# Setup and first-chunk schedule of the attention phase: sequence projection order and banks, value-unit splitting moved partly into the first chunk, and a per-chunk maximum

A Trainium2 kernel in raw Bass, reviewed for correctness before it was run.

## The reference

~~~python
import numpy as np
import jax
import jax.numpy as jnp
def _softmax(x, axis=-1):
    return jax.nn.softmax(x, axis=axis)
def _gelu(x):
    return jax.nn.gelu(x, approximate=True)
def _silu(x):
    return jax.nn.silu(x)
def _sigmoid(x):
    return jax.nn.sigmoid(x)
def _layernorm(x, axis=-1, eps=1e-05):
    m = jnp.mean(x, axis=axis, keepdims=True)
    v = jnp.var(x, axis=axis, keepdims=True)
    return (x - m) / jnp.sqrt(v + eps)
def _scatter_add(tgt, idx, src, axis=0):
    return tgt.at[idx].add(src)
def _segment_sum(src, seg, n):
    return jax.ops.segment_sum(src, seg, n)
kernel_name = 'mk_adj_ffn_d1_adj_r2_3ee162'
def setup_inputs(seed: int=0):
    np.random.seed(seed)
    _w = jnp.asarray
    def _rec_inputs():
        import jax
        import jax.numpy as jnp
        _gk = jax.random.key(seed)
        x = -0.0002928 + 1 * jax.random.normal(jax.random.fold_in(_gk, 1), (2048, 512), jnp.float32)
        _w = (1.0 + jnp.arange(2048, dtype=jnp.float32)) ** (-0.5)
        _w = _w / _w.mean()
        _pij = jnp.clip(0.00390625 * _w[:, None] * _w[None, :], 0.0, 1.0)
        _a = jax.random.uniform(jax.random.fold_in(_gk, 2), (2048, 2048)) < _pij
        _af = _a.astype(jnp.float32)
        adj = _af
        return (x, adj)
    x, adj = _rec_inputs()
    def _L0_gnn_setup():
        import jax, jax.numpy as jnp
        import numpy as np
        N = 2048
        D_IN = 512
        H = 16
        DH = D_IN // H
        ALPHA = 0.2
        MASK_VAL = -65500.0
        key = jax.random.key(seed)
        ks = jax.random.split(key, 7)
        x = jax.random.normal(ks[0], (N, D_IN), dtype=jnp.float32)
        adj = jax.random.randint(ks[1], (N, N), 0, 2).astype(jnp.float32)
        s = 1.0 / np.sqrt(D_IN)
        W_seq = jax.random.normal(ks[2], (D_IN, D_IN), dtype=jnp.float32) * s
        a1 = jax.random.normal(ks[3], (DH,), dtype=jnp.float32) / np.sqrt(DH)
        a2 = jax.random.normal(ks[4], (DH,), dtype=jnp.float32) / np.sqrt(DH)
        W_out = jax.random.normal(ks[5], (D_IN, D_IN), dtype=jnp.float32) * s
        b_out = jax.random.normal(ks[6], (D_IN,), dtype=jnp.float32) * 0.01
        return {'x': x, 'adj': adj, 'W_seq': W_seq, 'a1': a1, 'a2': a2, 'W_out': W_out, 'b_out': b_out}
    _L0_gnn_all = _L0_gnn_setup()
    _L0_gnn_in = {k: v for k, v in _L0_gnn_all.items() if k in ('W_seq', 'a1', 'a2', 'W_out', 'b_out')}
    del _L0_gnn_all
    def _L0_ffn_setup():
        import jax, jax.numpy as jnp
        import numpy as np
        B, S, D = (4, 1024, 512)
        E, H, K = (8, 1024, 2)
        key = jax.random.key(seed)
        k_x, k_g, k1, k2, k3 = jax.random.split(key, 5)
        x = jax.random.normal(k_x, (B, S, D), dtype=jnp.float32)
        Wg = jax.random.normal(k_g, (E, D), dtype=jnp.float32) * 0.02
        W1 = jax.random.normal(k1, (E, H, D), dtype=jnp.float32) * 0.02
        W2 = jax.random.normal(k2, (E, H, D), dtype=jnp.float32) * 0.02
        W3 = jax.random.normal(k3, (E, D, H), dtype=jnp.float32) * 0.02
        return {'x': x, 'Wg': Wg, 'W1': W1, 'W2': W2, 'W3': W3}
    _L0_ffn_all = _L0_ffn_setup()
    _L0_ffn_in = {k: v for k, v in _L0_ffn_all.items() if k in ('Wg', 'W1', 'W2', 'W3')}
    del _L0_ffn_all
    return {'x': x, 'adj': adj, 'L0_gnn_W_seq': _L0_gnn_in['W_seq'], 'L0_gnn_a1': _L0_gnn_in['a1'], 'L0_gnn_a2': _L0_gnn_in['a2'], 'L0_gnn_W_out': _L0_gnn_in['W_out'], 'L0_gnn_b_out': _L0_gnn_in['b_out'], 'L0_ffn_Wg': _L0_ffn_in['Wg'], 'L0_ffn_W1': _L0_ffn_in['W1'], 'L0_ffn_W2': _L0_ffn_in['W2'], 'L0_ffn_W3': _L0_ffn_in['W3']}
def reference(x, adj, L0_gnn_W_seq, L0_gnn_a1, L0_gnn_a2, L0_gnn_W_out, L0_gnn_b_out, L0_ffn_Wg, L0_ffn_W1, L0_ffn_W2, L0_ffn_W3):
    import jax
    import jax.numpy as jnp
    def _L0_gnn_ref(x, adj, W_seq, a1, a2, W_out, b_out):
        import jax, jax.numpy as jnp
        import numpy as np
        N = 2048
        D_IN = 512
        H = 16
        DH = D_IN // H
        ALPHA = 0.2
        MASK_VAL = -65500.0
        seq = (x @ W_seq).reshape(N, H, DH)
        score1 = jnp.einsum('nhd,d->hn', seq, a1)
        score2 = jnp.einsum('nhd,d->hn', seq, a2)
        scores = score1[:, :, None] + score2[:, None, :]
        scores = jax.nn.leaky_relu(scores, negative_slope=ALPHA)
        scores = scores + (1.0 - adj)[None, :, :] * MASK_VAL
        attn = jax.nn.softmax(scores, axis=-1)
        hidden = jnp.einsum('hij,jhd->ihd', attn, seq).reshape(N, D_IN)
        hidden = hidden @ W_out + b_out
        return jax.nn.elu(hidden)
    def _L0_ffn_ref(x, Wg, W1, W2, W3):
        import jax, jax.numpy as jnp
        import numpy as np
        B, S, D = (4, 1024, 512)
        E, H, K = (8, 1024, 2)
        scores = jnp.einsum('bsd,ed->bse', x, Wg)
        topk_scores, topk_idx = jax.lax.top_k(scores, K)
        topk_probs = jax.nn.softmax(topk_scores, axis=-1)
        gating = jnp.sum(jax.nn.one_hot(topk_idx, E, dtype=x.dtype) * topk_probs[..., None], axis=-2)
        h1 = jnp.einsum('bsd,ehd->bseh', x, W1)
        h2 = jnp.einsum('bsd,ehd->bseh', x, W2)
        hidden = jax.nn.silu(h1) * h2
        expert_out = jnp.einsum('bseh,edh->bsed', hidden, W3)
        y = jnp.einsum('bse,bsed->bsd', gating, expert_out)
        return y
    x = x + _L0_gnn_ref(_layernorm(x, axis=-1), adj, L0_gnn_W_seq, L0_gnn_a1, L0_gnn_a2, L0_gnn_W_out, L0_gnn_b_out)
    x = x + _L0_ffn_ref(_layernorm(x, axis=-1)[None], L0_ffn_Wg, L0_ffn_W1, L0_ffn_W2, L0_ffn_W3)[0]
    return x
_drawn_inputs = setup_inputs
def setup_inputs(seed=0):
    import zlib
    import numpy as np
    out = dict(_drawn_inputs(seed))
    spreads = {}
    factors = {'L0_gnn_b_out': 6.431}
    for name, (base, spread) in spreads.items():
        noise = np.random.default_rng([zlib.crc32(name.encode()), seed]).standard_normal(out[name].shape)
        drawn = base * np.exp(spread * noise) if base else spread * noise
        out[name] = jnp.asarray(drawn.astype(out[name].dtype))
    for name, factor in factors.items():
        out[name] = (out[name] * factor).astype(out[name].dtype)
    return out
~~~

## The kernel before

This version passed the check below.

Parts that the change does not touch are left out, as marked.

~~~python
import concourse.bass as bass
from concourse import mybir
from contextlib import ExitStack
F32 = mybir.dt.float32
F32R = mybir.dt.float32r
F8 = mybir.dt.float8e5
U8 = mybir.dt.uint8
BF16 = mybir.dt.bfloat16
I32 = mybir.dt.int32
ALU = mybir.AluOpType
ACT = mybir.ActivationFunctionType
AX = mybir.AxisListType
P = 128
N, D = 2048, 512
H, DH = 16, 32
E, HID = 8, 1024
KT = D // P
NT = N // P
CH = 512
NC = N // CH
TPC = CH // P
Q = DH + 1
Q2 = 2 * Q
PARTS = 3
EPS = 1e-5
BIG = float(2 ** 60)
HG = 4
NG = H // HG
UT = 4
UPG = NT // UT
BJ = 4
NB = NT // BJ
SLOTS = NB * H
RING = 8
ON_ACT = 3
ONE8 = 0x3C
AVS = 5
TILE_BYTES = 6 * D * 4
XT_REST = (KT * N + KT * D - TPC * D - KT * D - D) * 4 - TILE_BYTES
SETUP_AT = (TILE_BYTES + XT_REST + 2 * UT * HG * Q2 * 4 + 2 * NT * H * 4 + 2 * NT * CH
            + NT * H * PARTS * Q2 * 2 + 4 * NT * H * 4)
UN = E * HID // P
GH = 2
GPE = HID // P // GH
GROUPS = UN // GH
WU = 2 * KT * P + D
def build(nc, x, adjT, W_seq, a1, a2, W_out, b_out, WgT, ffn_w, out):
    ctx = ExitStack()
    with ctx:
        def keep(name, shape, dt, where=None):
            return (where or ctx).enter_context(nc.sbuf_tensor(name, shape, dt))
        def sem(name):
            return ctx.enter_context(nc.semaphore(name))
        s1_rows = nc.dram_tensor("s1_rows", [NC * H, CH], F32, kind="Internal").ap()
        x2_dram = nc.dram_tensor("x2_dram", [NT - TPC, P, D], F32, kind="Internal").ap()
        xh_dram = nc.dram_tensor("xh_dram", [NC - 1, P, KT, CH], F32, kind="Internal").ap()
        xl_dram = nc.dram_tensor("xl_dram", [NC - 1, P, KT, CH], F32, kind="Internal").ap()
# ... lines 58 to 65 left out
        bank = [ctx.enter_context(nc.psum_tensor(f"bank{i}", [P, 512], F32)) for i in range(8)]
# ... lines 67 to 80 left out
        A = ExitStack()
# ... lines 82 to 87 left out
        keep("rest_of_xT", [P, XT_REST], U8, A)
        uvf = keep("uvf", [P, 2, UT, HG, Q2], F32, A)
        col_B = keep("col_B", [P, NT, H], F32, A)
        col_D = keep("col_D", [P, NT, H], F32, A)
        adj = keep("adj", [P, NT, CH], F8, A)
        adj_next = keep("adj_next", [P, NT, CH], F8, A)
        X0 = ExitStack()
        xall = keep("xall", [P, NT, D], F32, X0)
        wtmp = keep("wtmp", [P, KT * H, DH], F32, X0)
        a_rows = keep("a_rows", [P, 2, DH], F32, X0)
        X0.close()
        uv = keep("uv", [P, NT, H, PARTS * Q2], BF16, A)
        s2_big = keep("s2_big", [P, NT, H], F32, A)
        s2_neg = keep("s2_neg", [P, NT, H], F32, A)
        row_a = keep("row_a", [P, NT, H], F32, A)
        row_c = keep("row_c", [P, NT, H], F32, A)
        s1_bc = keep("s1_bc", [P, HG, CH], F32, A)
        mask = keep("mask", [P, RING, BJ, CH], F8, A)
        sums = keep("sums", [P, TPC, HG, Q2], F32, A)
        av = keep("av", [P, 2, TPC, HG, Q], F32, A)
        rden = keep("rden", [P, TPC, HG], F32, A)
        empty = keep("empty", [P, CH], U8, A)
        A.close()
        X2 = ExitStack()
        keep("below", [P, SETUP_AT], U8, X2)
        w12 = keep("w12", [P, KT, 2 * H], F32, X2)
        s21T = keep("s21T", [2 * H, N], F32, X2)
        gmax = keep("gmax", [H, 1], F32, X2)
        gdiag = keep("gdiag", [H, H], F32, X2)
        gcol = keep("gcol", [P, H], F32, X2)
        y_col = keep("y_col", [P, NT, H], F32, X2)
        ylo = keep("ylo", [P, NT, H], F32, X2)
        s2c = keep("s2c", [P, NT, H], F32, X2)
        bst0 = keep("bst0", [P, NT, 6], F32, X2)
        mv0 = keep("mv0", [P, NT, 2], F32, X2)
        rs0 = keep("rs0", [P, 4, NT], F32, X2)
        X2.close()
        B = ctx
        w_raw = keep("w_raw", [P, 2, WU], F32, B)
        w_hi, w_lo = [keep("w_hi0", [P, GH, WU], F32R, B)], [keep("w_lo0", [P, GH, WU], F32R, B)]
        X3 = ExitStack()
        z4 = keep("z4", [P, TPC, D], F32, X3)
        ez4 = keep("ez4", [P, TPC, D], F32, X3)
        xn4 = keep("xn4", [P, TPC, D], F32, X3)
        X3.close()
        w_hi.append(keep("w_hi1", [P, GH, WU], F32R, B))
        w_lo.append(keep("w_lo1", [P, GH, WU], F32R, B))
        h_hi = keep("h_hi", [P, 2, GH, CH], F32R, B)
        h_lo = keep("h_lo", [P, 2, GH, CH], F32R, B)
        act_s = keep("act_s", [P, GH, CH], F32, B)
        act_g = keep("act_g", [P, GH, CH], F32, B)
        XH = [keep(f"XH{c}", [P, KT, CH], F32R, B) for c in range(NC)]
        XL = [keep(f"XL{c}", [P, KT, CH], F32R, B) for c in range(NC)]
# ... lines 141 to 167 left out
        su_sT = sem("su_sT")
        su_sTc = sem("su_sTc")
        su_cols = sem("su_cols")
        su_g = sem("su_g")
        seq_ready = sem("seq_ready")
        seq_used = sem("seq_used")
        hi_ready = sem("hi_ready")
        rest_ready = sem("rest_ready")
        mid_ready = sem("mid_ready")
        uv_ready = sem("uv_ready")
        held = sem("held")
        relu_ready = sem("relu_ready")
# ... lines 180 to 226 left out
        Z_ALL, X_ALL, N_ALL, C_ALL = 2, 5, 4, 6
        TR, PR = bank[6], bank[7]
        C_LAST, T_LAST = NC - 1, NT - TPC
        HIDDEN_DONE = C_ALL * NG * NC
        LAST_VAR = 4 * TPC + 1
        V32 = lambda ap: ap.bitcast(I32)
        TAKE = {NB * h + NB - 1 + 6: h for h in range(H)}
        AV_DONE = [-(-NT * (p + 1) // AVS) - 1 for p in range(NT)]
        TAKE_AV = {t + 6: p for p, t in enumerate(AV_DONE)}
        COMBINE = {NB * HG * (g + 1) - 1 + 7: g for g in range(NG)}
        TR1 = {8: 0, 9: 1, 16: 2, 17: 3}
        HIDT = {14: 0, 15: 1, 22: 2, 23: 3}
        PROJ = {24 + 8 * k: k for k in range(TPC)}
        TOK_Z = {30 + 8 * k: k for k in range(TPC)}
        TOK_EXP = {31 + 8 * k: k for k in range(TPC)}
        TOK_X = {32 + 8 * k: k for k in range(TPC)}
        TOK_N = {34 + 8 * k: k for k in range(TPC)}
        TR2 = {35 + 8 * k: k for k in range(TPC)}
        TOK_HL = {min(41 + 8 * k, SLOTS - 1): k for k in range(TPC)}
        DEGREES = 58
        MAKE_AT = {n: (NT // AVS) * (n - UPG) + (n - UPG) * (NT % AVS) // AVS + 1 for n in range(UPG, UPG * NG)}
        SEQ = {at - 6: n for n, at in MAKE_AT.items()}
        MAKE = {at: n for n, at in MAKE_AT.items()}
        HI = REST = {at + 1: n for n, at in MAKE_AT.items()}
        MID = LOW = {at + 2: n for n, at in MAKE_AT.items()}
        def seq_bank(n):
            return bank[(2, 3, 6, 4)[n]] if n < UPG else bank[6 + n % 2]
        def unit(n):
            g, q = n // UPG, n % UPG
            return slice(UT * q, UT * (q + 1)), slice(HG * g, HG * (g + 1))
        block = ctx.enter_context(nc.Block())
        SU_VAR, SU_XN, SU_DIAG, SU_COLS, SU_W12 = [0] * 4, [0] * NT, [0], [0], [0]
        GATE_EXP = 13
        SU = [0]
        def setup_vector(dve):
            def step(ins, wait=None):
                ins.then_inc(su_dve, 1)
                SU[0] += 1
                return SU[0]
            def settle():
                dve.wait_ge(su_dve, SU[0])
            for q in range(4):
                dve.wait_ge(x_in[q], 16)
                ts = range(4 * q, 4 * q + 4)
                for t in ts:
                    step(nc.vector.bn_stats(bst0[:, t, :], xall[:, t, :]))
                settle()
                for t in ts:
                    step(nc.vector.bn_aggr(mv0[:, t, :], bst0[:, t, :]))
                settle()
                qs = slice(4 * q, 4 * q + 4)
                SU_VAR[q] = step(nc.vector.tensor_scalar(rs0[:, 0, qs], mv0[:, qs, 1], EPS, None, ALU.add))
                dve.wait_ge(su_pool, 5 + q)
                newton(dve, rs0[:, 0, qs], rs0[:, 1, qs], rs0[:, 2, qs], step, settle)
                settle()
                for t in ts:
                    SU_XN[t] = step(nc.vector.tensor_scalar(xall[:, t, :], xall[:, t, :], mv0[:, t, 0:1],
                                                            rs0[:, 1, t:t + 1], ALU.subtract, ALU.mult))
                if q == 0:
                    score_weights(dve, step, settle)
            dve.wait_ge(su_sTc, NC)
            step(nc.vector.reduce_max(gmax[:], s21T[0:H, :], axis=AX.X))
            settle()
            SU_DIAG[0] = step(nc.vector.tensor_scalar(gdiag[:], ident[0:H, 0:H], gmax[:, 0:1], None, ALU.mult))
            dve.wait_ge(su_g, 1)
            step(nc.vector.tensor_copy(gcol[:], bank[1][:, 0:H]))
            settle()
            gb = gcol[:].unsqueeze(1).broadcast_to([P, NT, H])
            cols = bank[0][:].rearrange("p (t s) -> p t s", t=NT)
            dve.wait_ge(su_cols, 1)
            step(nc.vector.tensor_tensor(s2c[:], cols[:, :, 0:H], gb, ALU.subtract))
            step(nc.vector.tensor_tensor(y_col[:], cols[:, :, H:2 * H], gb, ALU.add))
            step(nc.vector.tensor_scalar(s2_big[:], cols[:, :, 0:H], BIG, None, ALU.mult))
            step(nc.vector.tensor_scalar(s2_neg[:], cols[:, :, 0:H], -1.0, None, ALU.mult))
            settle()
            step(nc.vector.tensor_scalar(ylo[:], y_col[:], 0.0, None, ALU.min))
            settle()
            SU_COLS[0] = step(nc.vector.tensor_scalar(y_col[:], y_col[:], 0.0, None, ALU.max))
        def score_weights(dve, step, settle):
            dve.wait_ge(w_in, 64)
            wv = w_seq[:].rearrange("p k (h d) -> p (k h) d", d=DH)
            for s in range(2):
                settle()
                step(nc.vector.tensor_tensor(wtmp[:], wv, a_rows[:, 1 - s, :].unsqueeze(1).broadcast_to([P, KT * H, DH]),
                                             ALU.mult))
                settle()
                step(nc.vector.tensor_reduce(w12[:, :, s * H:(s + 1) * H],
                                             wtmp[:].rearrange("p (k h) d -> p k h d", k=KT),
                                             axis=AX.X, op=ALU.add))
            step(nc.vector.tensor_copy(wg_hi[:], wg[:]))
            settle()
            step(nc.vector.tensor_tensor(wg_lo[:], wg[:], wg_hi[:].bitcast(F32), ALU.subtract))
            SU_W12[0] = SU[0]
        def newton(dve, v, y, t, step, settle):
            step(nc.vector.tensor_tensor(t, y, y, ALU.mult))
            settle()
            step(nc.vector.tensor_tensor(t, t, v, ALU.mult))
            settle()
            step(nc.vector.tensor_scalar(t, t, -0.5, 1.5, ALU.mult, ALU.add))
            settle()
            step(nc.vector.tensor_tensor(y, y, t, ALU.mult))
        @block.vector
        def _(dve):
            dve.wait_ge(const_ok, 1)
            setup_vector(dve)
            def uv_make(n):
                ts, hs = unit(n)
                if n == 0:
                    dve.wait_ge(su_act, 4)
                if n >= 2:
                    dve.wait_ge(uv_ready, n - 1)
                dve.wait_ge(seq_ready, n + 1)
                u = uvf[:, n % 2]
                sv = seq_bank(n)[:].rearrange("p (t h d) -> p t h d", t=UT, h=HG)
                for s, f in ((0, col_B), (1, col_D)):
                    nc.vector.tensor_copy(u[:, :, :, s * Q + DH], f[:, ts, hs])
                    last = nc.vector.tensor_tensor(u[:, :, :, s * Q:s * Q + DH], sv,
                                                   f[:, ts, hs].unsqueeze(3).broadcast_to([P, UT, HG, DH]), ALU.mult)
                last.then_inc(seq_used, 1)
            def uv_rest(n, low):
                part = uv[:, unit(n)[0], unit(n)[1], :]
                k = 1 if low else 0
                dve.wait_ge(mid_ready if low else hi_ready, n + 1)
                out_ = part[:, :, :, 2 * Q2:] if low else uvf[:, n % 2]
                nc.vector.tensor_tensor(out_, uvf[:, n % 2], part[:, :, :, k * Q2:(k + 1) * Q2],
                                        ALU.subtract).then_inc(uv_ready if low else rest_ready, 1)
            def fix_adj(c):
                dve.wait_ge(deg_ready, c + 1)
                nc.vector.tensor_scalar(empty[:], PR[:], 0.0, float(ONE8), ALU.is_equal, ALU.mult).then_inc(empty_ready, 1)
                if not isinstance(c, int):
                    dve.wait_ge(av_ready, NT * c)
                dve.wait_ge(empty_ready, c + 1)
                for q in range(4):
                    js = slice(4 * q, 4 * q + 4)
                    nc.vector.tensor_tensor(V32(adj[:, js, :]), V32(adj_next[:, js, :]),
                                            V32(empty[:]).unsqueeze(1).broadcast_to([P, 4, CH // 4]),
                                            ALU.bitwise_or).then_inc(adj_ok, 1)
                dve.wait_ge(adj_ok, 4 * (c + 1))
# ... lines 365 to 375 left out
            def take_sums(c, h):
                dve.wait_ge(batch_done, NB * (H * c + h + 1) + RING)
                for q in range(2):
                    last = nc.vector.tensor_reduce(
# ... lines 380 to 383 left out
            def take_av(c, p):
                g, t = p // TPC, p % TPC
                dve.wait_ge(av_ready, NT * c + p + 1)
                nc.vector.tensor_reduce(
                    av[:, g % 2, t],
                    bank[4 + p % 2][:, 0:HG * PARTS * Q].rearrange("p (h r q) -> p h q r", h=HG, r=PARTS),
                    axis=AX.X, op=ALU.add).then_inc(av_free, 1)
            def combine(c, g):
                n = C_ALL * (NG * c + g)
                a, u, v = av[:, g % 2], sums[:, :, :, 0:Q], sums[:, :, :, Q:Q2]
                ra, rc = (f[:, bass.ds(TPC * c, TPC), HG * g:HG * (g + 1)].unsqueeze(3).broadcast_to([P, TPC, HG, Q])
                          for f in (row_a, row_c))
                dve.wait_ge(sums_free, HG * (NG * c + g + 1) + 2)
                dve.sem_inc(held, 1)
                nc.vector.tensor_tensor(a, a, v, ALU.subtract).then_inc(comb, 1)
# ... lines 399 to 406 left out
                dve.wait_ge(tok_tr1, TPC * c + 1)
                nc.vector.tensor_tensor(hid[:, :, D // NG * g:D // NG * (g + 1)].rearrange("p t (h d) -> p t h d", d=DH),
                                        a[:, :, :, 0:DH], rden[:].unsqueeze(3).broadcast_to([P, TPC, HG, DH]),
                                        ALU.mult).then_inc(comb, 1)
# ... lines 411 to 444 left out
            def chunk(c):
                first = isinstance(c, int)
                T = TPC * (c - 1)
                fix_adj(c)
                for n in range(SLOTS):
                    masks(c, n)
                    if n + SLOTS in TAKE and not first:
                        take_sums(c - 1, TAKE[n + SLOTS])
                    if n in TAKE:
                        take_sums(c, TAKE[n])
                    if n in TAKE_AV:
                        take_av(c, TAKE_AV[n])
                    if n + SLOTS in COMBINE and not first:
                        combine(c - 1, COMBINE[n + SLOTS])
                    if n in COMBINE:
                        combine(c, COMBINE[n])
                    if not first:
                        if n in TOK_Z:
                            token_z(T + TOK_Z[n])
                        if n in TOK_X:
                            token_x(T + TOK_X[n])
                        if n in TOK_N:
                            token_norm(T + TOK_N[n])
                        if n in TOK_HL:
                            token_low(T + TOK_HL[n])
                    else:
                        if n in MAKE:
                            uv_make(MAKE[n])
                        if n in REST:
                            uv_rest(REST[n], False)
                        if n in LOW:
                            uv_rest(LOW[n], True)
            for n in range(UPG):
                uv_make(n)
                if n > 0:
                    uv_rest(n - 1, True)
                uv_rest(n, False)
            uv_rest(UPG - 1, True)
            chunk(0)
            with dve.Fori(1, NC) as c:
                chunk(c)
            for h in (H - 2, H - 1):
                take_sums(NC - 1, h)
            combine(NC - 1, NG - 1)
            def split_lo(u, s, par):
                dve.wait_ge(w_hi_ok, u + 1)
                nc.vector.tensor_tensor(w_lo[par][:, s, :], w_raw[:, s, :], w_hi[par][:, s, :].bitcast(F32),
                                        ALU.subtract).then_inc(w_lo_ok, 1)
            def make_gates():
                G = [0]
                def gstep(ins):
                    ins.then_inc(gate_dve, 1)
                    G[0] += 1
                    dve.wait_ge(gate_dve, G[0])
                b8 = lambda r: top[:, r, :].unsqueeze(2).broadcast_to([P, NT, E])
                dve.wait_ge(const_ok, 1 + E)
                rk = rank[:].unsqueeze(1).broadcast_to([P, NT, E])
                dve.wait_ge(sc_ready, 1)
                gstep(nc.vector.tensor_copy(sc[:], bank[7][:, 0:NT * E].rearrange("p (t e) -> p t e", e=E)))
                gstep(nc.vector.tensor_reduce(top[:, 0, :], sc[:], axis=AX.X, op=ALU.max))
                for r, eq in ((0, eq1), (1, eq2)):
                    gstep(nc.vector.tensor_tensor(eq[:], sc[:], b8(r), ALU.is_equal))
                    gstep(nc.vector.tensor_tensor(eq[:], eq[:], rk, ALU.mult))
                    gstep(nc.vector.tensor_reduce(top[:, 3, :], eq[:], axis=AX.X, op=ALU.max))
                    gstep(nc.vector.tensor_tensor(eq[:], eq[:], b8(3), ALU.is_equal))
                    if r == 0:
                        gstep(nc.vector.scalar_tensor_tensor(sc[:], eq[:], -3.0e38, sc[:], ALU.mult, ALU.add))
                        gstep(nc.vector.tensor_reduce(top[:, 1, :], sc[:], axis=AX.X, op=ALU.max))
                gstep(nc.vector.tensor_tensor(top[:, 2, :], top[:, 1, :], top[:, 0, :], ALU.subtract))
                assert G[0] == GATE_EXP, G[0]
# ... lines 515 to 588 left out
            def two_groups(i, last):
                for k in range(2 * NC):
                    grp = 2 * i + k // NC
                    S = 2 * NC * i + k
# ... lines 593 to 604 left out
        def _(sp):
# ... lines 606 to 609 left out
            for i in range(4):
                sp.dma_start(xall[:, 4 * i:4 * i + 4, :], xv[:, 4 * i:4 * i + 4, :]).then_inc(x_in[i], 16)
                if i == 0:
# ... lines 613 to 615 left out
                    sp.dma_start(wg[:], WgT.rearrange("(k p) e -> p k e", p=P)).then_inc(w_in, 16)
            sp.wait_ge(su_sTc, NC)
            sp.dma_start(s1_rows.rearrange("(c h) i -> h c i", h=H),
                         s21T[H:2 * H, :].rearrange("h (c i) -> h c i", c=NC)).then_inc(s1_out, 16)
            sp.wait_ge(s1_out, 16)
            sp.wait_ge(su_act, 4)
# ... lines 622 to 639 left out
            def chunk(c):
                first = isinstance(c, int)
                T = TPC * (c - 1)
                if not first:
                    load_xt(T)
                for h in range(H):
                    sp.wait_ge(mask_ready, SLOTS * c + NB * (h + 1))
                    sp.sem_inc(held, 1)
                    row = (H * c + h + HG) % (NC * H) if h >= H - HG else H * c + h + HG
# ... lines 649 to 656 left out
                if first:
                    sp.wait_ge(uv_ready, UPG * NG)
                    sp.dma_start(w_out[:], W_out.rearrange("(k p) n -> p k n", p=P)).then_inc(wo_in, 16)
                    sp.dma_start(b_row[:], b_out.partition_broadcast(P)).then_inc(wo_in, 16)
# ... lines 661 to 688 left out
        def _(pool):
            adj_v = adjT.rearrange("(j p) i -> p j i", p=P)
            def load_adj(c):
                for q in range(4):
                    pool.dma_start(adj_next[:, 4 * q:4 * q + 4, :],
                                   adj_v[:, 4 * q:4 * q + 4, c * CH:(c + 1) * CH]).then_inc(adj_in, 16)
            nc.gpsimd.memset(ident[:], 0.0).then_inc(su_pool, 1)
            nc.gpsimd.memset(ones[:], 1.0).then_inc(su_pool, 1)
# ... lines 697 to 721 left out
        def _(act):
            for t in range(NT):
# ... lines 724 to 726 left out
                if t % TPC == TPC - 1:
                    c = t // TPC
                    act.wait_ge(su_sT, c + 1)
                    nc.scalar.copy(s21T[:, c * CH:(c + 1) * CH], bank[4 + c % 2][0:2 * H, :]).then_inc(su_sTc, 1)
            act.wait_ge(su_dve, SU_COLS[0])
            nc.scalar.activation(col_B[:], s2c[:], ACT.Exp).then_inc(su_act, 1)
# ... lines 733 to 735 left out
            def uv_part(n, k):
                act.wait_ge(rest_ready if k else seq_used, n + 1)
                nc.scalar.copy(uv[:, unit(n)[0], unit(n)[1], k * Q2:(k + 1) * Q2],
                               uvf[:, n % 2]).then_inc(mid_ready if k else hi_ready, 1)
            def relus(c, n):
                h, b = n // NB, n % NB
                if b == 0:
                    act.wait_ge(s1_in[h % HG], 16 * (NG * c + h // HG + 1))
                act.wait_ge(batch_done, SLOTS * c + n + 1)
                act.sem_inc(held, 1)
                for k in range(ON_ACT):
                    last = nc.scalar.activation(mask[:, n % RING, k, :], s1_bc[:, h % HG, :], ACT.Relu, scale=BIG,
                                                bias=s2_big[:, BJ * b + k, h:h + 1], saturate=False)
                last.then_inc(relu_ready, 1)
            def hidT_copy(T, k):
# ... lines 751 to 758 left out
                nc.scalar.copy(xh[:], TR[:].rearrange("p (k i) -> p k i", k=KT)).then_inc(tok_xh, 1)
            def chunk(c):
                first = isinstance(c, int)
                T = TPC * (c - 1)
                for n in range(SLOTS):
                    relus(c, n)
                    if not first:
                        if n in HIDT:
                            hidT_copy(T + HIDT[n], HIDT[n])
                        if n in TOK_EXP:
                            elu_exp(T + TOK_EXP[n])
                        if n in TOK_HL:
                            xh_copy(T + TOK_HL[n])
                    else:
                        if n in HI:
                            uv_part(HI[n], 0)
                        if n in MID:
                            uv_part(MID[n], 1)
            for n in range(UPG):
                for k in range(2):
                    uv_part(n, k)
            chunk(0)
            with act.Fori(1, NC) as c:
                chunk(c)
            def split_hi(grp, s, par):
                act.wait_ge(raw_in[s], 16 * (grp + 1))
                if not isinstance(grp, int) or grp > 0:
                    act.wait_ge(y_ready, TPC * NC * (grp - 1) + 2 * TPC)
                nc.scalar.copy(w_hi[par][:, s, :], w_raw[:, s, :]).then_inc(w_hi_ok, 1)
            def silu(S):
                for ht in range(GH):
                    n = GH * S + ht
                    act.wait_ge(h1_ready, n + 1)
                    act.wait_ge(g_ready, n + 1)
                    nc.scalar.activation(act_s[:, ht, :], bank[2 * ht][:], ACT.Silu).then_inc(silu_ready, 1)
            for k in range(TPC):
                act.wait_ge(last_tr1, k + 1)
                nc.scalar.copy(hidT[:, k], bank[4 + k][:].rearrange("p (k i) -> p k i", k=KT)).then_inc(last_hidT, 1)
# ... lines 797 to 803 left out
            def keep_scores(c):
                act.wait_ge(row_ready, c + 1)
                nc.scalar.copy(scT[:, c * CH:(c + 1) * CH], bank[4 + c % 2][0:E, :]).then_inc(row_kept, 1)
            silu(0)
            for c in range(2):
# ... lines 809 to 813 left out
            def two_groups(i, last):
                for k in range(2 * NC):
                    grp = 2 * i + k // NC
                    S = 2 * NC * i + k
                    if not (last and k == 2 * NC - 1):
                        silu(S + 1)
                    if isinstance(i, int) and S == 0:
                        for c in range(2, NC):
                            keep_scores(c)
                        act.wait_ge(gate_dve, GATE_EXP)
                        nc.scalar.activation(top[:, 2, :], top[:, 2, :], ACT.Exp).then_inc(gate_exp, 1)
                    if k % NC < GH and not (last and k >= NC):
                        split_hi(grp + 1, k % NC, (k // NC + 1) % 2)
            two_groups(0, False)
            with act.Fori(1, GROUPS // 2 - 1) as i:
                two_groups(i, False)
            two_groups(GROUPS // 2 - 1, True)
        @block.tensor
        def _(pe):
# ... lines 833 to 840 left out
            pe.wait_ge(const_ok, 1)
            def project_seq(n):
                g, q = n // UPG, n % UPG
                if g > 0:
                    pe.wait_ge(seq_used, n - 1)
                for i in range(UT):
                    t = UT * q + i
                    for k in range(KT):
                        last = mm(seq_bank(n)[:, i * P:(i + 1) * P], xT[:, k, t * P:(t + 1) * P],
                                  w_seq[:, k, g * P:(g + 1) * P], start=(k == 0), stop=(k == KT - 1))
                last.then_inc(seq_ready, 1)
            def score_rows(c):
                pe.wait_ge(su_dve, SU_W12[0])
                if c >= 2:
                    pe.wait_ge(su_sTc, c - 1)
                for k in range(KT):
                    last = mm(bank[4 + c % 2][0:2 * H, :], w12[:, k, :], xT[:, k, c * CH:(c + 1) * CH],
                              start=(k == 0), stop=(k == KT - 1))
                last.then_inc(su_sT, 1)
            pe.wait_ge(w_in, 64)
            for t in range(NT):
                pe.wait_ge(su_dve, SU_XN[t])
                if t >= 2:
                    pe.wait_ge(su_xT, t - 1)
                for k in range(KT):
                    last = nc.tensor.transpose(bank[t % 2][:, k * P:(k + 1) * P], xall[:, t, k * P:(k + 1) * P], ident[:])
                last.then_inc(su_tr, 1)
                if t % TPC == TPC - 1:
                    pe.wait_ge(su_xT, t + 1)
                    score_rows(t // TPC)
                    if t // TPC >= 1:
                        project_seq(t // TPC - 1)
            pe.wait_ge(su_sTc, NC - 1)
            project_seq(UPG - 1)
            pe.wait_ge(su_sTc, NC)
            for t in range(NT):
                last = nc.tensor.transpose(bank[0][:, t * 2 * H:(t + 1) * 2 * H], s21T[:, t * P:(t + 1) * P],
                                           ident[0:2 * H, 0:2 * H])
            last.then_inc(su_cols, 1)
            pe.wait_ge(su_dve, SU_DIAG[0])
            mm(bank[1][:, 0:H], ones[0:H, :], gdiag[:], start=True, stop=True).then_inc(su_g, 1)
            def degrees(c):
                pe.wait_ge(adj_in, 64 * (c + 1))
                pe.sem_inc(held, 1)
                for j in range(NT):
                    last = mm(PR[:], ones_bf[:], adj_next[:, j, :], start=(j == 0), stop=(j == NT - 1))
                last.then_inc(deg_ready, 1)
            def head_batch(c, n):
                h, b = n // NB, n % NB
                if b == 0:
                    pe.wait_ge(sums_free, H * c + h + 1)
                pe.wait_ge(mask_ready, SLOTS * c + n + 1)
                pe.sem_inc(held, 1)
                for k in range(BJ):
                    j = BJ * b + k
                    for t in range(TPC):
                        o = (t % 2) * PARTS * Q2
                        last = mm(bank[2 * (h % 2) + t // 2][:, o:o + PARTS * Q2],
                                  mask[:, n % RING, k, t * P:(t + 1) * P], uv[:, j, h, :],
                                  start=(j == 0 and t % 2 == 0), stop=(j == NT - 1), skip_group_check=True)
                last.then_inc(batch_done, 1)
            def adj_v(c, n):
                for m in range(AVS * n, min(AVS * (n + 1), NT * NT)):
                    p, j = m // NT, m % NT
                    g, t = p // TPC, p % TPC
                    if j == 0:
                        pe.wait_ge(av_free, NT * c + p + 1)
                        pe.sem_inc(held, 1)
                        if t == 0 and isinstance(c, int):
                            pe.wait_ge(uv_ready, UPG * (g + 1))
                    rhs = uv[:, j, HG * g:HG * (g + 1), :].rearrange("p h (r q) -> p h r q", r=PARTS)[:, :, :, Q:Q2]
                    mm_ = mm(bank[4 + p % 2][:, 0:HG * PARTS * Q], adj[:, j, t * P:(t + 1) * P], rhs,
                             start=(j == 0), stop=(j == NT - 1))
                    if j == NT - 1:
                        mm_.then_inc(av_ready, 1)
            def tok_transpose(T, k):
                if k >= 2:
                    pe.wait_ge(tok_hidT, T - 1)
                for q in range(KT):
                    last = nc.tensor.transpose((TR, PR)[k % 2][:, q * P:(q + 1) * P], hid[:, k, q * P:(q + 1) * P], ident[:])
                last.then_inc(tok_tr1, 1)
            def tok_project(T, k):
                for q in range(KT):
                    last = mm(PR[:], hidT[:, k, q, :], w_out[:, q, :], start=(q == 0), stop=(q == KT - 1))
                last.then_inc(tok_proj, 1)
            def tok_transpose2(T):
                pe.wait_ge(tok_n, N_ALL * (T + 1))
                for k in range(KT):
                    last = nc.tensor.transpose(TR[:, k * P:(k + 1) * P], xn[:, k * P:(k + 1) * P], ident[:])
                last.then_inc(tok_tr2, 1)
            def chunk(c):
                first = isinstance(c, int)
                T = TPC * (c - 1)
                pe.wait_ge(adj_ok, 4 * (c + 1))
                for n in range(SLOTS):
                    if first and n % (NB * HG) == 0:
                        pe.wait_ge(uv_ready, UPG * (n // (NB * HG) + 1))
                    head_batch(c, n)
                    if first and n in SEQ:
                        project_seq(SEQ[n])
                    adj_v(c, n)
                    if not first:
                        if n in TR1:
                            if TR1[n] == 0:
                                pe.wait_ge(comb, C_ALL * NG * c)
                            tok_transpose(T + TR1[n], TR1[n])
                        if n in PROJ:
                            if PROJ[n] == 0:
                                pe.wait_ge(tok_hidT, T + TPC)
                            else:
                                pe.wait_ge(tok_z, Z_ALL * (T + PROJ[n]))
                            tok_project(T, PROJ[n])
                        if n in TR2:
                            if TR2[n] > 0:
                                pe.wait_ge(tok_low, T + TR2[n])
                            tok_transpose2(T + TR2[n])
                    if n == DEGREES:
                        if not first:
                            pe.wait_ge(tok_z, Z_ALL * (T + TPC))
                        degrees(c + 1)
                if first:
                    pe.wait_ge(wo_in, 32)
            degrees(0)
            pe.wait_ge(empty_ready, 1)
            for n in range(UPG, UPG + 2):
                project_seq(n)
            chunk(0)
            with pe.Fori(1, NC) as c:
                chunk(c)
            def three(out_, hi, lo, rhi, rlo, start, stop):
                mm(out_, hi, rhi, start=start, stop=False)
                mm(out_, hi, rlo, start=False, stop=False)
                return mm(out_, lo, rhi, start=False, stop=stop)
            def up(S, grp, par, c):
                if c == 0:
# ... lines 976 to 987 left out
            def down(S, grp, par, hpar, c):
                pe.wait_ge(hid_ready, GH * (S + 1))
                for tt in range(TPC):
                    pe.wait_ge(y_used, TPC * S + tt + 1)
                    if isinstance(S, int) and S == 0 and tt == TPC - 1:
                        pe.wait_ge(gate_dve, 1)
                    for ht in range(GH):
# ... lines 995 to 998 left out
            def score_rows_of(c):
                if c < C_LAST:
                    pe.wait_ge(XT_in[c], 32)
                    pe.wait_ge(last_z, 2 * (c % 2 + 1))
                else:
                    pe.wait_ge(last_low, TPC)
                if c >= 2:
# ... lines 1006 to 1036 left out
            def two_groups(i, last):
                for k in range(2 * NC):
                    grp = 2 * i + k // NC
                    S = 2 * NC * i + k
# ... lines 1041 to 1052 left out
def kernel(**inputs):
# ... lines 1054 to 1067 left out
    args = [nc.dram_tensor(k, v.shape, mybir.dt.from_np(v.dtype), kind="ExternalInput").ap() for k, v in arrays.items()]
    args.append(nc.dram_tensor("out", (N, D), F32, kind="ExternalOutput").ap())
# ... lines 1070 to 1073 left out
~~~

## The change

The change shortens the setup before the first attention chunk. Only value units 0 and 1 of the first head group are built up front. Units 2 and 3 move into the first slots of chunk 0, with the later units one slot further on, and the tensor engine waits per unit instead of for the whole group. The score maximum is taken chunk by chunk as score rows arrive, and the first projections are issued earlier into reassigned PSUM banks.

~~~diff
--- before.py
+++ after.py
@@ -111,8 +111,9 @@
         X2 = ExitStack()
         keep("below", [P, SETUP_AT], U8, X2)
         w12 = keep("w12", [P, KT, 2 * H], F32, X2)
         s21T = keep("s21T", [2 * H, N], F32, X2)
+        gmax4 = keep("gmax4", [H, NC], F32, X2)
         gmax = keep("gmax", [H, 1], F32, X2)
         gdiag = keep("gdiag", [H, H], F32, X2)
         gcol = keep("gcol", [P, H], F32, X2)
         y_col = keep("y_col", [P, NT, H], F32, X2)
@@ -243,15 +244,16 @@
         TOK_N = {34 + 8 * k: k for k in range(TPC)}
         TR2 = {35 + 8 * k: k for k in range(TPC)}
         TOK_HL = {min(41 + 8 * k, SLOTS - 1): k for k in range(TPC)}
         DEGREES = 58
-        MAKE_AT = {n: (NT // AVS) * (n - UPG) + (n - UPG) * (NT % AVS) // AVS + 1 for n in range(UPG, UPG * NG)}
+        MAKE_AT = {n: (NT // AVS) * (n - UPG) + (n - UPG) * (NT % AVS) // AVS + 2 for n in range(UPG, UPG * NG)}
         SEQ = {at - 6: n for n, at in MAKE_AT.items()}
+        MAKE_AT.update({UPG - 2: 0, UPG - 1: 1})
         MAKE = {at: n for n, at in MAKE_AT.items()}
         HI = REST = {at + 1: n for n, at in MAKE_AT.items()}
         MID = LOW = {at + 2: n for n, at in MAKE_AT.items()}
         def seq_bank(n):
-            return bank[(2, 3, 6, 4)[n]] if n < UPG else bank[6 + n % 2]
+            return bank[(2, 6, 3, 5)[n]] if n < UPG else bank[6 + n % 2]
         def unit(n):
             g, q = n // UPG, n % UPG
             return slice(UT * q, UT * (q + 1)), slice(HG * g, HG * (g + 1))
         block = ctx.enter_context(nc.Block())
@@ -283,10 +285,13 @@
                     SU_XN[t] = step(nc.vector.tensor_scalar(xall[:, t, :], xall[:, t, :], mv0[:, t, 0:1],
                                                             rs0[:, 1, t:t + 1], ALU.subtract, ALU.mult))
                 if q == 0:
                     score_weights(dve, step, settle)
-            dve.wait_ge(su_sTc, NC)
-            step(nc.vector.reduce_max(gmax[:], s21T[0:H, :], axis=AX.X))
+            for c in range(NC):
+                dve.wait_ge(su_sTc, c + 1)
+                step(nc.vector.reduce_max(gmax4[:, c:c + 1], s21T[0:H, c * CH:(c + 1) * CH], axis=AX.X))
+            settle()
+            step(nc.vector.reduce_max(gmax[:], gmax4[:], axis=AX.X))
             settle()
             SU_DIAG[0] = step(nc.vector.tensor_scalar(gdiag[:], ident[0:H, 0:H], gmax[:, 0:1], None, ALU.mult))
             dve.wait_ge(su_g, 1)
             step(nc.vector.tensor_copy(gcol[:], bank[1][:, 0:H]))
@@ -473,14 +478,13 @@
                         if n in REST:
                             uv_rest(REST[n], False)
                         if n in LOW:
                             uv_rest(LOW[n], True)
-            for n in range(UPG):
-                uv_make(n)
-                if n > 0:
-                    uv_rest(n - 1, True)
-                uv_rest(n, False)
-            uv_rest(UPG - 1, True)
+            uv_make(0)
+            uv_make(1)
+            for low in (False, True):
+                for n in range(2):
+                    uv_rest(n, low)
             chunk(0)
             with dve.Fori(1, NC) as c:
                 chunk(c)
             for h in (H - 2, H - 1):
@@ -773,10 +777,10 @@
                         if n in HI:
                             uv_part(HI[n], 0)
                         if n in MID:
                             uv_part(MID[n], 1)
-            for n in range(UPG):
-                for k in range(2):
+            for k in range(2):
+                for n in range(2):
                     uv_part(n, k)
             chunk(0)
             with act.Fori(1, NC) as c:
                 chunk(c)
@@ -865,19 +869,21 @@
                 for k in range(KT):
                     last = nc.tensor.transpose(bank[t % 2][:, k * P:(k + 1) * P], xall[:, t, k * P:(k + 1) * P], ident[:])
                 last.then_inc(su_tr, 1)
                 if t % TPC == TPC - 1:
+                    c = t // TPC
                     pe.wait_ge(su_xT, t + 1)
-                    score_rows(t // TPC)
-                    if t // TPC >= 1:
-                        project_seq(t // TPC - 1)
-            pe.wait_ge(su_sTc, NC - 1)
-            project_seq(UPG - 1)
+                    if c == 0:
+                        project_seq(c)
+                    score_rows(c)
+                    if 0 < c < NC - 1:
+                        project_seq(c)
             pe.wait_ge(su_sTc, NC)
             for t in range(NT):
                 last = nc.tensor.transpose(bank[0][:, t * 2 * H:(t + 1) * 2 * H], s21T[:, t * P:(t + 1) * P],
                                            ident[0:2 * H, 0:2 * H])
             last.then_inc(su_cols, 1)
+            project_seq(UPG - 1)
             pe.wait_ge(su_dve, SU_DIAG[0])
             mm(bank[1][:, 0:H], ones[0:H, :], gdiag[:], start=True, stop=True).then_inc(su_g, 1)
             def degrees(c):
                 pe.wait_ge(adj_in, 64 * (c + 1))
@@ -905,10 +911,14 @@
                     g, t = p // TPC, p % TPC
                     if j == 0:
                         pe.wait_ge(av_free, NT * c + p + 1)
                         pe.sem_inc(held, 1)
-                        if t == 0 and isinstance(c, int):
+                        if t == 0 and g > 0 and isinstance(c, int):
                             pe.wait_ge(uv_ready, UPG * (g + 1))
+                        if p == 1 and isinstance(c, int):
+                            pe.wait_ge(seq_used, UPG)
+                    if p == 0 and j % UT == 0 and isinstance(c, int):
+                        pe.wait_ge(uv_ready, j // UT + 1)
                     rhs = uv[:, j, HG * g:HG * (g + 1), :].rearrange("p h (r q) -> p h r q", r=PARTS)[:, :, :, Q:Q2]
                     mm_ = mm(bank[4 + p % 2][:, 0:HG * PARTS * Q], adj[:, j, t * P:(t + 1) * P], rhs,
                              start=(j == 0), stop=(j == NT - 1))
                     if j == NT - 1:
@@ -932,10 +942,14 @@
                 first = isinstance(c, int)
                 T = TPC * (c - 1)
                 pe.wait_ge(adj_ok, 4 * (c + 1))
                 for n in range(SLOTS):
-                    if first and n % (NB * HG) == 0:
+                    if first and n < UPG:
+                        pe.wait_ge(uv_ready, n + 1)
+                    elif first and n % (NB * HG) == 0:
                         pe.wait_ge(uv_ready, UPG * (n // (NB * HG) + 1))
+                    if first and n == NB:
+                        pe.wait_ge(seq_used, UPG)
                     head_batch(c, n)
                     if first and n in SEQ:
                         project_seq(SEQ[n])
                     adj_v(c, n)
~~~

## The check

The check is the build for the chip, then a run in the instruction-level simulator with its race detector on. The run must end, and the outputs must be finite and agree with the reference within bounds. The ways it can end:

A. it passes
B. a data race: two accesses to the same memory (SBUF, PSUM or DRAM) that nothing orders, a PSUM bank conflict among them
C. a semaphore race: a wait that different increments can meet, or an increment or clear that is not ordered with a wait and can change what the wait sees
D. deadlock or hang: instructions wait on each other for ever, whether the build finds the cycle, the simulator stops, or the run times out
E. NaN or inf turns up in an output or on the way
F. wrong values: finite, but they differ from the reference by more than the check allows
G. a read of memory that was never written or still holds another tile's data, or an access out of bounds
H. the build refuses the kernel: no space, an operand or instruction that the hardware rules do not allow, or a check of the builder such as low-precision accumulation
I. the chip stops the program with an error

## The review, before the run

**Maximum.** Each `reduce_max(gmax4[:, c:c + 1], ...)` waits `su_sTc >= c + 1`, so its part of `s21T` is written. A `settle()` stands before the final reduce. `gmax4` takes 16 bytes a partition in the X2 overlay, whose bytes are reused only after `su_act` or `s1_in`. Safe.

**Setup projections and banks.** `project_seq(0..2)` run after `su_xT` reaches 4, 8 and 12, and `w_in >= 64` was waited earlier. Units now use banks 2, 6, 3, 5.
- Bank 5 held score rows for c = 1 and 3. Unit 3 is projected after `pe.wait_ge(su_sTc, NC)`, so ScalarE has read them.
- Bank 6 is reused by unit 4, which waits `seq_used >= 3`. Unit 1 is released at 2.
- Head 1 uses banks 2 and 3 from slot 4, and `if first and n == NB` waits `seq_used >= UPG`.
- `adj_v` with p = 1 uses bank 5 behind the same wait.

All ordered.

**Prologue.** VectorE runs make 0, make 1, rest 0, rest 1, low 0, low 1. ScalarE runs hi 0, hi 1, mid 0, mid 1. Every wait between these two is met by an earlier step of the other engine. It ends with `seq_used` = 2, `rest_ready` = 2, `uv_ready` = 2.

**PE before chunk 0.** `project_seq(4)` waits `seq_used >= 3` and `project_seq(5)` waits 4. Those come from VectorE slots 0 and 1. `degrees(0)` is already done, and the mask ring holds 8 slots, so VectorE should reach them without PE progress. No cycle here.

**Slots of chunk 0: least trusted.** With NT = 16, AVS = 5, UPG = 4, `MAKE_AT` gives unit 4 → 0 + 0 + 2 = 2, unit 5 → 5, unit 6 → 8. The update adds unit 2 → 0 and unit 3 → 1. `REST` is one slot later and `LOW` two. In each slot VectorE issues `MAKE`, then `REST`, then `LOW`:
- slot 0: make 2, which needs `uv_ready >= 1`; it is 2.
- slot 1: make 3, which needs `uv_ready >= 2`; it is 2. Then rest 2.
- slot 2: make 4, then rest 3, then low 2.

`uv_make(4)` executes `dve.wait_ge(uv_ready, n - 1)`, so it waits for 3. The only increment of `uv_ready` is in `uv_rest(n, True)`. The prologue supplied two. The third is `uv_rest(2, True)`, because `LOW[2] = 2`. It sits in the same slot but after `uv_make(4)` on the same engine.

The Trainium skill's PSUM page describes the VectorE queue as strict FIFO, so nothing behind the wait can satisfy it. The wait itself is justified: units 2 and 4 share `uvf[:, 0]`, and low 2 still reads it.

The old schedule finished units 0 to 3 before the chunk, so `uv_ready` was 4 when `uv_make(4)` waited for 3. An offset of 3 instead of 2 would put make 4 in slot 3, after low 2. Later units are spaced three or four slots apart, so only this place collides.

**Consequence.** PE stops in slot 1, where `adj_v` reaches p = 0, j = 8 and waits `uv_ready >= 3`. ScalarE completes mid 2 in its slot 2, waits in slot 3 for rest 4's predecessors or runs on into the ring limit, and then stops too. No other engine increments `uv_ready`.

**Anything earlier?** The `uvf` and `uv` hand-offs go through `seq_used`, `hi_ready`, `rest_ready` and `mid_ready` in order, and each has one producing engine. PE reads of `uv` wait per unit: `uv_ready >= n + 1` for head 0 and `j // UT + 1` for p = 0. No race, unwritten read or numeric change shows before the stall. Shapes are legal and the extra space is trivial.

Chances: A 2%, B 2%, C 1%, D 92%, E 0.5%, F 1%, G 0.5%, H 0.5%, I 0.5%.

Forecast: D

## The result

The version deadlocked.

~~~text
DeadlockException: Deadlock detected!
simulate(): machine quiescent with 11 timeline(s) still parked — deadlock:
  core 0 I-243: parked on SemWait { wait: SyncWait { sync_type: semaphore, id: 138, ant_name: Some("uv_ready"), wait_mode: sem_ge_imm, wait_value: Some(3), wait_reg: None }, receive_overhead_ns: 11 }
  core 0 I-2738: parked on SemWait { wait: SyncWait { sync_type: semaphore, id: 142, ant_name: Some("mask_ready"), wait_mode: sem_ge_imm, wait_value: Some(4), wait_reg: None }, receive_overhead_ns: 0 }
  core 0 I-3183: parked on SemWait { wait: SyncWait { sync_type: semaphore, id: 149, ant_name: Some("adj_ok"), wait_mode: sem_ge_imm, wait_value: Some(8), wait_reg: None }, receive_overhead_ns: 8 }
  core 0 I-3329: parked on SemWait { wait: SyncWait { sync_type: semaphore, id: 134, ant_name: Some("seq_used"), wait_mode: sem_ge_imm, wait_value: Some(5), wait_reg: None }, receive_overhead_ns: 8 }
  core 0 I-3331: parked on DeviceAcquire { device: Engine { engine: Activation, component: WAIT_STAGE }, role: OTHER, parts: DeviceParts { mask: 65535, mode: 0 } }
  core 0 I-3334: parked on DeviceAcquire { device: Engine { engine: Activation, component: WAIT_STAGE }, role: OTHER, parts: DeviceParts { mask: 65535, mode: 0 } }
  core 0 I-4879: parked on DeviceAcquire { device: Engine { engine: PE, component: WAIT_STAGE }, role: OTHER, parts: DeviceParts { mask: 65535, mode: 0 } }
  core 0 I-4879: parked on SemWait { wait: SyncWait { sync_type: semaphore, id: 138, ant_name: Some("uv_ready"), wait_mode: sem_ge_imm, wait_value: Some(3), wait_reg: None }, receive_overhead_ns: 29 }
  core 0 I-4880: parked on DeviceAcquire { device: Engine { engine: PE, component: WAIT_STAGE }, role: OTHER, parts: DeviceParts { mask: 65535, mode: 0 } }
  core 0 I-4883: parked on DeviceAcquire { device: Engine { engine: PE, component: WAIT_STAGE }, role: OTHER, parts: DeviceParts { mask: 65535, mode: 0 } }
  Core 0: DVE waits for an instruction of its own.
  The program has branches, so an instruction said to be still to come may never run.
  Core 0: DVE is stuck at I-243 (EventSemaphore, just before kernel.py:347): uv_ready (Sem138) is 2 and must be >= 3. DVE I-251 (TensorTensor, kernel.py:356) would add 1, but comes 6 instructions after this wait, on the same engine; 13 more instructions would add to it.
  Core 0: PL is stuck at I-3183 (DMACopy, kernel.py:697): adj_ok (Sem149) is 4 and must be >= 8. DVE I-738 (TensorTensor, kernel.py:366) would add 1, but comes 283 instructions after I-243, where DVE is stuck; 3 more instructions would add to it.
[cut]
~~~

## The repair

A later version passed the same check. Against the failing version:

~~~diff
--- before.py
+++ after.py
@@ -467,24 +467,24 @@
                         if n in TOK_Z:
                             token_z(T + TOK_Z[n])
                         if n in TOK_X:
                             token_x(T + TOK_X[n])
                         if n in TOK_N:
                             token_norm(T + TOK_N[n])
                         if n in TOK_HL:
                             token_low(T + TOK_HL[n])
                     else:
+                        if n in LOW:
+                            uv_rest(LOW[n], True)
+                        if n in REST:
+                            uv_rest(REST[n], False)
                         if n in MAKE:
                             uv_make(MAKE[n])
-                        if n in REST:
-                            uv_rest(REST[n], False)
-                        if n in LOW:
-                            uv_rest(LOW[n], True)
             uv_make(0)
             uv_make(1)
             for low in (False, True):
                 for n in range(2):
                     uv_rest(n, low)
             chunk(0)
             with dve.Fori(1, NC) as c:
                 chunk(c)
             for h in (H - 2, H - 1):
@@ -768,22 +768,22 @@
                     relus(c, n)
                     if not first:
                         if n in HIDT:
                             hidT_copy(T + HIDT[n], HIDT[n])
                         if n in TOK_EXP:
                             elu_exp(T + TOK_EXP[n])
                         if n in TOK_HL:
                             xh_copy(T + TOK_HL[n])
                     else:
+                        if n in MID:
+                            uv_part(MID[n], 1)
                         if n in HI:
                             uv_part(HI[n], 0)
-                        if n in MID:
-                            uv_part(MID[n], 1)
             for k in range(2):
                 for n in range(2):
                     uv_part(n, k)
             chunk(0)
             with act.Fori(1, NC) as c:
                 chunk(c)
             def split_hi(grp, s, par):
                 act.wait_ge(raw_in[s], 16 * (grp + 1))
                 if not isinstance(grp, int) or grp > 0:
~~~

## Which parts matter

Each of these was run through the same check:

- only the part of the repair at lines 476 to 481 (from `if n in MAKE:`) of the failing version: passed the check
- only the part of the repair at lines 777 to 780 (from `if n in HI:`) of the failing version: deadlocked, as before

## Why

The fault is the order of three lines in the `first` branch of the VectorE loop in `chunk`, combined with the new slot numbers. In each slot the failing version traces `if n in MAKE:`, then `if n in REST:`, then `if n in LOW:`.

`MAKE_AT` now ends in `+ 2`, and the `update` adds unit 2 at slot 0 and unit 3 at slot 1. Unit 4 is at 0 + 0 + 2 = 2. `LOW` is `at + 2`, so unit 2's low part also falls in slot 2.

Slot 2 therefore traces `uv_make(4)`, then `uv_rest(3, False)`, then `uv_rest(2, True)`. `uv_make(4)` begins with `dve.wait_ge(uv_ready, n - 1)`, which asks for 3. Only `uv_rest(n, True)` increments `uv_ready`. The prologue ran it for units 0 and 1, so the value is 2, and the third increment is `uv_rest(2, True)`.

In code order the waiter stands first and the instruction that would release it stands after it, on the same engine. The tool says this: DVE is stuck at I-243, `uv_ready (Sem138) is 2 and must be >= 3`, and I-251 `comes 6 instructions after this wait, on the same engine`. The "13 more instructions" agree with 16 units less the two done and I-251 itself.

The other waits follow from this one:
- ScalarE, in slot 3, runs `uv_part(4, 0)`, which waits `seq_used >= 5`. Its fifth increment belongs to `uv_make(4)`.
- PE waits `uv_ready >= 3`. By the code it first does so in slot 1, where `adj_v` reaches p = 0, j = 8.
- `mask_ready >= 4` is the sync engine's wait for the end of head 0, that is, for VectorE's slot 3.
- PL's `adj_ok >= 8` needs the next chunk's `fix_adj`, 283 instructions after I-243.

None of these engines holds what VectorE needs.

The wait itself is right. Units 2 and 4 share `uvf[:, 0]`, and the low part of unit 2 still reads it. The earlier version completed units 0 to 3 before the chunk, so `uv_ready` was already 4 when unit 4 asked for 3.

The repair at lines 476 to 481 moves `LOW` and `REST` ahead of `MAKE`. Slot 2 then runs low 2, rest 3, make 4. Low 2 needs `mid_ready >= 3`, which ScalarE gives in its slot 2 after rest 2 of slot 1. `uv_ready` becomes 3 and make 4 proceeds. The wait is kept and is now met by the very read that it protects, so this is a cure. That part alone passed the check.

The ScalarE swap at lines 777 to 780 is neither sufficient nor needed: alone it deadlocked as before, and the check passes without it. It puts mid 3 ahead of hi 4 in slot 3, so that mid 3 does not queue behind the wait for make 4. Whether that gains time is not shown.

The bank reassignment, the split maximum and the PE waits take no part in the stall: VectorE waits for a later instruction of its own, and those parts are unchanged in the version that passed.

The evidence does not settle which of the two moves on VectorE suffices. By the trace, moving only `LOW` ahead of `MAKE` should be enough (not run). An offset of 3 in `MAKE_AT` would put make 4 in slot 3, after low 2 (not run). Alone it would not be sound: `SEQ` is `at - 6`, so unit 5, at 6, would get the key 0, and `project_seq(5)` would be traced both before the chunk and in slot 0, which leaves `seq_ready` one ahead of the units.

## On a chip

It would hang a chip too. The Trainium skill's PSUM page describes the VectorE queue as strict FIFO, so the increment behind the wait cannot be reached, and the page on debugging hangs names an unsatisfiable set of semaphore waits as a cause of hangs and describes how a stalled execute ends in a timeout. No chip run is shown.

## The review in hindsight

The review named the fault and the letter. The deciding step was to write out `MAKE_AT` as slot numbers, then list slot 2 in traced order: "make 4, then rest 3, then low 2". It set the needed value of `uv_ready`, 3, against the two increments of the prologue. The tool reports the same values and the same engine.

Its prediction for PE, a wait for `uv_ready >= 3` at p = 0, j = 8, agrees with the parked wait.

One sentence is loose: ScalarE "waits in slot 3 for rest 4's predecessors or runs on into the ring limit". The code fixes this exactly. `HI` puts unit 4 in slot 3, and `uv_part(4, 0)` waits `seq_used >= 5`, as the tool shows. `rest_ready` guards only the k = 1 copies, and mid 3 stands behind that wait in the same slot. This does not alter the forecast.

The remedy it offered, an offset of 3, is not the one that was run, and by itself it would have `project_seq(5)` traced twice through `SEQ`, which the review did not notice. The repair kept the slots and turned the order within a slot around.

## What to carry to other kernels

When stages of a software pipeline are moved to new slots, list for each engine the instructions of every slot in traced order. Where a wait's last needed increment comes from the same engine, check that it stands earlier there; where it comes from another engine, check that nothing before it on that engine waits, directly or through a third engine, for work that stands behind this wait. Two stages of one engine that fall in the same slot and share a buffer need the one that frees it traced before the one that waits to refill it. Work items that used to be finished in a prologue may have been what met a wait in the first slots, so recount the semaphore values there.
